# A change to a kernel

A Trainium2 kernel in raw Bass for eight cores. Each change is traced through the code before it is run; then its result is given, and at the end why.

## The inputs

From the reference program:

~~~python
kernel_name = 'mk_seq_postln_d1_jaxref_1024_14341f'
def setup_inputs(seed: int = 0):
    np.random.seed(seed)
    _w = jnp.asarray
    def _L0_attn_setup():
        import jax, jax.numpy as jnp
        import numpy as np
        B, S, H = (2, 8192, 1024)
        NUM_HEADS = 16
        HEAD_DIM = H // NUM_HEADS
        KERNEL = 7
        DILATION = 1
        SCALE = 1.0 / np.sqrt(HEAD_DIM)
        key = jax.random.key(seed)
        ks = jax.random.split(key, 9)
        init = 0.02
        return {'hidden_states': jax.random.normal(ks[0], (B, S, H), dtype=jnp.float32), 'w_q': jax.random.normal(ks[1], (H, H), dtype=jnp.float32) * init, 'b_q': jnp.zeros((H,), dtype=jnp.float32), 'w_k': jax.random.normal(ks[2], (H, H), dtype=jnp.float32) * init, 'b_k': jnp.zeros((H,), dtype=jnp.float32), 'w_v': jax.random.normal(ks[3], (H, H), dtype=jnp.float32) * init, 'b_v': jnp.zeros((H,), dtype=jnp.float32), 'w_o': jax.random.normal(ks[4], (H, H), dtype=jnp.float32) * init, 'b_o': jnp.zeros((H,), dtype=jnp.float32)}
    _L0_attn_in = _L0_attn_setup()
    def _L0_ffn_setup():
        import jax, jax.numpy as jnp
        import numpy as np
        B, T, C, E, K = (4, 4096, 1024, 8, 2)
        H = 4 * C
        key = jax.random.key(seed)
        ks = jax.random.split(key, 7)
        s = 0.02
        return {'x': jax.random.normal(ks[0], (B, T, C), jnp.float32), 'gate_w': jax.random.normal(ks[1], (C, E), jnp.float32) * s, 'gate_b': jnp.zeros((E,), jnp.float32), 'w1': jax.random.normal(ks[2], (E, C, H), jnp.float32) * s, 'b1': jnp.zeros((E, H), jnp.float32), 'w2': jax.random.normal(ks[3], (E, H, C), jnp.float32) * s, 'b2': jnp.zeros((E, C), jnp.float32)}
    _L0_ffn_in = _L0_ffn_setup()
    _d = {
        "L0_attn_hidden_states": _L0_attn_in["hidden_states"],
        "L0_attn_w_q": _L0_attn_in["w_q"],
        "L0_attn_b_q": _L0_attn_in["b_q"],
        "L0_attn_w_k": _L0_attn_in["w_k"],
        "L0_attn_b_k": _L0_attn_in["b_k"],
        "L0_attn_w_v": _L0_attn_in["w_v"],
        "L0_attn_b_v": _L0_attn_in["b_v"],
        "L0_attn_w_o": _L0_attn_in["w_o"],
        "L0_attn_b_o": _L0_attn_in["b_o"],
        "L0_ffn_gate_w": _L0_ffn_in["gate_w"],
        "L0_ffn_gate_b": _L0_ffn_in["gate_b"],
        "L0_ffn_w1": _L0_ffn_in["w1"],
        "L0_ffn_b1": _L0_ffn_in["b1"],
        "L0_ffn_w2": _L0_ffn_in["w2"],
        "L0_ffn_b2": _L0_ffn_in["b2"],
    }
    _x0 = _d["L0_attn_hidden_states"]
    _d["L0_attn_hidden_states"] = jax.random.normal(jax.random.fold_in(jax.random.key(seed), 1), (2, 8192, 1024), dtype=_x0.dtype)
    del _x0
    return _d
~~~

## The kernel

This version passes the check below. Parts that the changes do not touch are left out, as marked.

~~~python
import numpy as np
from contextlib import ExitStack
import concourse.bass as bass
import concourse.mybir as mybir
from concourse.bass_utils import run_bass_kernel_spmd
from concourse.alu_op_type import AluOpType
F32 = mybir.dt.float32
BF16 = mybir.dt.bfloat16
I32 = mybir.dt.int32
AF = mybir.ActivationFunctionType
AX = mybir.AxisListType
SEQ = 8192
D = 1024
CORE_T = 2048
NE = 8
HF = 4096
NG = 4
# ... lines 18 to 27 left out
CAP = 576
ROWS = 2048
XROWS = NE * ROWS
DMA_SEMS = ("sSET", "sSETp", "sXB0", "sXB1", "sXB2", "sXB3", "sWQA", "sWQB", "sWKA", "sWKB",
# ... lines 32 to 38 stand in the diff
        self.nc = nc
        names = list(DMA_SEMS) + ["sPE", "sACT", "sDVE", "sPL"]
        self.h = {n: stack.enter_context(nc.semaphore(n)) for n in names}
# ... lines 42 to 45 left out
    def op(self, eng, fn, waits=(), inc=None, k=1):
        ev = None
        if inc is not None:
            self.v[inc] += k
            ev = (inc, self.v[inc])
        ws = tuple(w for w in waits if w is not None)
        self.q[eng].append((fn, ws, inc, k))
        return ev
    def flush(self, name):
        q = self.q
        self.q = {e: [] for e in ENGS}
        with self.nc.Block(name) as blk:
            for eng in ENGS:
# ... lines 59 to 61 left out
                def body(engobj, ops=ops, eng=eng):
                    for fn, waits, incname, k in ops:
# ... lines 64 to 72 left out
                            inst.then_inc(self.h[incname], k)
                getattr(blk, _DEC[eng])(body)
        for n in self.v:
# ... lines 76 to 99 stand in the diff
            lambda e: e.dma_start(
                w1b[g][:].rearrange("p (c n) -> p c n", c=8),
                w1_d.ap()[e_i, :, g * GCOLS:(g + 1) * GCOLS].rearrange("(c p) n -> p c n", p=128)),
            waits=[h_ev.get((e_i - 1, g * 8 + 7))], inc="sW1_%d" % g, k=16)
    def load_w2(e_i, g):
        w2_ev[(e_i, g)] = p.op(
            "pool",
            lambda e: e.dma_start(
                w2b[g][:].rearrange("p (c n) -> p c n", c=8),
# ... lines 109 to 137 stand in the diff
        wt = [xg_ev[e_i], xt_ev.get((e_i, tt - 2))]
# ... lines 139 to 149 stand in the diff
            "dve",
            lambda e: e.tensor_copy(
                xgT[:].rearrange("p (c n) -> p c n", c=8)[:, :, tt * 128: tt * 128 + rows],
                bank.rearrange("p (c n) -> p c n", c=8)[:, :, 0:rows]),
            waits=[last, h_ev.get((e_i - 1, 31))], inc="sDVE")
    def up(e_i, j):
        g, b = j // 8, j % 2
        wm = [w1_ev[(e_i, g)]]
        if j >= 2:
            wm.append(relu_ev[(e_i, j - 2)])
        else:
            wm += [xt_ev[(e_i, tt)] for tt in range(TT + 1)]
        for k in range(8):
            for n in range(2):
                last = p.op(
# ... lines 165 to 172 left out
        h_ev[(e_i, j)] = last
        relu_ev[(e_i, j)] = p.op(
            "act",
            lambda e: e.activation(
# ... lines 177 to 189 stand in the diff
            for fs in range(2):
                if t < TT:
                    out = pY[pb][:, fs * 512: fs * 512 + 512]
# ... lines 193 to 196 left out
                last = p.op(
# ... lines 198 to 200 left out
                        w2b[g][:, (j % 8) * D + fs * 512: (j % 8) * D + fs * 512 + 512],
                        start=(j == 0), stop=(j == 31)),
                    waits=w if fs == 0 else (),
# ... lines 204 to 259 stand in the diff
        sb3 = lambda n, s, d: S3.enter_context(nc.sbuf_tensor(name + "_" + n, s, d))
        NB = 4
        xl = [sb3("x%d" % i, [128, D], F32) for i in range(NB)]
# ... lines 263 to 267 left out
        xl_ev, ga_ev, gb_ev, r2_ev, ap_ev, so_ev = ({} for _ in range(6))
        def fetch(t):
            b, par = t % NB, t % 2
            w = [ap_ev.get(t - NB), r2_ev.get(t - NB)]
            xl_ev[t] = p.op("sp", lambda e: e.dma_start(xl[b][:], x1_d.ap()[t * 128: t * 128 + 128, :]),
                            waits=w + [xl_ev.get(t - 2)], inc="sXL%d" % par, k=16)
            ga_ev[t] = p.op("pool", lambda e: e.indirect_dma_start(
                ya[b][:], None, yd_d.ap(),
                bass.IndirectOffsetOnAxis(slot[:, 2 * t: 2 * t + 1], 0)),
                waits=w + [ga_ev.get(t - 2)], inc="sGA%d" % par, k=16)
            gb_ev[t] = p.op("pool", lambda e: e.indirect_dma_start(
                yb[b][:], None, yd_d.ap(),
                bass.IndirectOffsetOnAxis(slot[:, 2 * t + 1: 2 * t + 2], 0)),
                waits=[gb_ev.get(t - 2)], inc="sGB%d" % par, k=16)
        for t in range(3):
            fetch(t)
        for t in range(16):
            b, par, s0 = t % NB, t % 2, (t % NB) * 16
            r1 = p.op("dve", lambda e, b=b, t=t: e.scalar_tensor_tensor(
# ... lines 287 to 291 left out
            for q in range(2):
                bn = p.op("dve", lambda e, b=b, q=q, s0=s0: e.bn_stats(
                    st[:, s0 + q * 6: s0 + q * 6 + 6], ya[b][:, q * 512:(q + 1) * 512]),
                    waits=[r2_ev[t]], inc="sDVE")
            ag = p.op("dve", lambda e, s0=s0: e.bn_aggr(st[:, s0 + 12: s0 + 14], st[:, s0: s0 + 12]),
                      waits=[bn], inc="sDVE")
            ln = p.op("act", lambda e, s0=s0: e.activation(
                st[:, s0 + 14: s0 + 15], st[:, s0 + 13: s0 + 14], AF.Ln, scale=1.0, bias=eps_ap),
                waits=[ag], inc="sACT")
            rs = p.op("act", lambda e, s0=s0: e.activation(
                st[:, s0 + 14: s0 + 15], st[:, s0 + 14: s0 + 15], AF.Exp, scale=-0.5),
                waits=[ln], inc="sACT")
            nm = p.op("dve", lambda e, s0=s0: e.scalar_tensor_tensor(
                st[:, s0 + 15: s0 + 16], st[:, s0 + 12: s0 + 13], -1.0, st[:, s0 + 14: s0 + 15],
                AluOpType.mult, AluOpType.mult), waits=[rs], inc="sDVE")
            ap_ev[t] = p.op("act", lambda e, b=b, par=par, s0=s0: e.activation(
                og[par][:], ya[b][:], AF.Identity, scale=st[:, s0 + 14: s0 + 15],
                bias=st[:, s0 + 15: s0 + 16]), waits=[nm, so_ev.get(t - 2)], inc="sACT")
            if t + 3 < 16:
                fetch(t + 3)
            so_ev[t] = p.op("sp", lambda e, par=par, t=t: e.dma_start(
                out_d.ap()[t * 128: t * 128 + 128, :], og[par][:]),
                waits=[ap_ev[t]], inc="sO%d" % par, k=16)
        p.op("sp", lambda e: e.nop(), waits=[("sO0", p.v["sO0"]), ("sO1", p.v["sO1"])])
# ... lines 316 to 324 stand in the diff
            sb4 = lambda n, s, d: S4.enter_context(nc.sbuf_tensor("g_" + n, s, d))
            ps4 = lambda n, s, d: S4.enter_context(nc.psum_tensor("g_" + n, s, d))
            sem = lambda n: S4.enter_context(nc.semaphore("g" + n))
# ... lines 328 to 334 left out
            b2f = sb4("b2f", [128, D], F32)
            b1 = sb4("b1", [128, 32], F32)
            cur = sb4("cur", [1, 4], I32)
            ys = sb4("ys", [128, D], F32)
# ... lines 339 to 341 left out
            fX, fW, fV, fP, fA, fD, fS, fC, fG = (sem(n) for n in ("X", "W", "V", "P", "A", "D", "S", "C", "G"))
            nc.vector.memset(xs[:], 0.0).then_inc(fD, 1)
            nc.vector.memset(ys[:], 0.0).then_inc(fD, 1)
            nc.sync.wait_ge(fD, 2)
            with nc.Fori(0, XROWS // 128) as z:
                nc.sync.dma_start(xg_d.ap()[bass.ds(z * 128, 128), :], xs[:]).then_inc(fX, 16)
                nc.sync.dma_start(yg_d.ap()[bass.ds(z * 128, 128), :], ys[:]).then_inc(fX, 16)
                nc.sync.wait_ge(fX, 32)
                nc.all_engine_barrier()
                nc.gpsimd.sem_clear(fX)
                nc.all_engine_barrier()
            for t in range(16):
                nc.gpsimd.dma_start(xs[:], v["x1_d"].ap()[t * 128:(t + 1) * 128, :]).then_inc(fG, 16)
                nc.gpsimd.wait_ge(fG, 16 + 48 * t)
                for k in range(2):
                    nc.gpsimd.indirect_dma_start(
                        xg_d.ap(), bass.IndirectOffsetOnAxis(v["slot"][:, 2 * t + k: 2 * t + k + 1], 0),
# ... lines 359 to 368 stand in the diff
            nc.all_engine_barrier()
            with nc.Fori(0, NE) as ex:
                nc.sync.dma_start(cur[0:1, 0:1], cnt_d.ap()[:, bass.ds(ex, 1)]).then_inc(fX, 16)
                nc.sync.wait_ge(fX, 16)
                nc.all_engine_barrier()
                nc.gpsimd.sem_clear(fX)
                nc.all_engine_barrier()
# ... lines 376 to 384 stand in the diff
                        nc.tensor.wait_ge(fX, 48)
                        for c in range(8):
                            tr = nc.tensor.transpose(pT[:, c * 128:(c + 1) * 128], xs[:, c * 128:(c + 1) * 128], id_bf[:])
                        tr.then_inc(fP, 1)
                        nc.scalar.wait_ge(fX, 48)
                        nc.scalar.wait_ge(fP, 1)
                        nc.scalar.copy(xT[:], pT[:]).then_inc(fA, 1)
                        for g in range(NG):
# ... lines 393 to 418 left out
                            for j in range(8):
                                nc.scalar.activation(
                                    hb[:, j * 128:(j + 1) * 128], pHg[:, j * 128:(j + 1) * 128], AF.Relu,
                                    bias=b1[:, g * 8 + j:g * 8 + j + 1], scale=1.0).then_inc(fA, 1)
# ... lines 423 to 444 left out
class Attn:
    def __init__(self, p, v, sb, ps):
# ... lines 447 to 452 left out
        self.pb = [sb("pb%d" % i, [128, D], BF16) for i in range(2)]
# ... lines 454 to 456 left out
        self.xr = [sb("xr%d" % i, [128, D], F32) for i in range(4)]
# ... lines 458 to 460 left out
        self.sm = [sb("sm%d" % i, [128, 16], F32) for i in range(2)]
        self.st = [sb("st%d" % i, [128, 20], F32) for i in range(4)]
        self.lgs = sb("lgs", [128, 16 * NE], F32)
# ... lines 464 to 470 stand in the diff
        self.pO = ps("pO", [128, 1024], F32)
        self.pj = [ps("pj%d" % i, [128, 512], F32) for i in range(2)]
        self.tr = [ps("tr%d" % i, [128, D], BF16) for i in range(2)]
# ... lines 474 to 479 left out
        self.rt_ev = None
        self.rp_ev = None
        self.tiles = []
# ... lines 483 to 500 left out
    def load_x(self, n):
        c, i, r, rows = self.tiles[n]
# ... lines 503 to 506 left out
    def x_trans(self, n):
        c, i, r, rows = self.tiles[n]
        b, k = n % 4, self.tr_bank()
        id_bf = self.v["id_bf"]
        for d in range(8):
            ev = self.p.op(
# ... lines 513 to 527 left out
    def qk(self, c, w, j):
# ... lines 529 to 532 left out
        for d in range(8):
            ev = self.p.op(
# ... lines 535 to 543 left out
        self.qk_ev[(c, w, j)] = self.pj_free[k] = self.p.op(
            "act", lambda e: e.activation(self.qkT[w][c % 2][:, j * WC: j * WC + n], self.pj[k][:, 0:n],
                                          AF.Identity, bias=self.v["bqk"][:, w * 8 + j: w * 8 + j + 1],
                                          scale=1.0),
            waits=we, inc="sACT")
    def v_win(self, b):
# ... lines 550 to 554 left out
        for d in range(8):
            for h in range(2):
                ev = self.p.op(
# ... lines 558 to 566 left out
    def scores(self, u):
# ... lines 568 to 571 left out
        for d in range(8):
            for b in range(2):
                off = d * WC + row0(2 * u + b) - row0(CHUNKS[c][0])
                for h in range(2):
                    ev = p.op(
# ... lines 577 to 641 left out
    def o_trans(self, u):
        k = self.tr_bank()
        for d in range(8):
            ev = self.p.op(
# ... lines 646 to 660 left out
        src = self.tr[k][:].rearrange("p (d n) -> p d n", d=8)
        dst = self.oT[:].rearrange("p (d n) -> p d n", d=8)
        first = segs[0][0]
        last = segs[-1][0] + segs[-1][2] - 1
# ... lines 665 to 674 left out
    def value_bias(self):
        p, v = self.p, self.v
        for f in range(2):
            k = self.pj_bank()
            for part in range(2):
                for d in range(8):
                    ev = p.op(
# ... lines 682 to 699 left out
    def o_proj(self, t):
        p = self.p
        b, st = t % 4, self.st[t % 4]
        xr = self.xr[b]
# ... lines 704 to 706 left out
        for f in range(2):
            k = self.pj_bank()
            for d in range(8):
                ev = p.op(
# ... lines 711 to 716 left out
            a = self.pj_free[k] = p.op(
                "dve", lambda e, f=f, k=k: e.tensor_add(xr[:, f * 512: f * 512 + 512], self.pj[k][:],
                                                        xr[:, f * 512: f * 512 + 512]),
                waits=[ev, self.xa_ev[t]], inc="sDVE")
            bn.append(p.op("dve", lambda e, f=f: e.bn_stats(st[:, f * 6: f * 6 + 6],
                                                            xr[:, f * 512: f * 512 + 512]),
                           waits=[a, self.ap_ev.get(t - 4)], inc="sDVE"))
        self.bn_ev[t] = bn[1]
    def norm(self, t, cast):
        p = self.p
        b, st = t % 4, self.st[t % 4]
        xr = self.xr[b]
        ag = p.op("dve", lambda e: e.bn_aggr(st[:, 12:14], st[:, 0:12]), waits=[self.bn_ev[t]], inc="sDVE")
        ln = p.op("act", lambda e: e.activation(st[:, 14:15], st[:, 13:14], AF.Ln, scale=1.0, bias=self.v["eps"]),
                  waits=[ag], inc="sACT")
        rs = p.op("act", lambda e: e.activation(st[:, 14:15], st[:, 14:15], AF.Exp, scale=-0.5),
                  waits=[ln], inc="sACT")
        nm = p.op("dve", lambda e: e.scalar_tensor_tensor(
            st[:, 15:16], st[:, 12:13], -1.0, st[:, 14:15], AluOpType.mult, AluOpType.mult),
            waits=[rs], inc="sDVE")
# ... lines 737 to 745 stand in the diff
            inc="sDVE" if cast == "dve" else "sPL")
    def gate(self, t):
        p = self.p
        k = self.tr_bank()
        for d in range(8):
            ev = p.op(
# ... lines 752 to 757 left out
        self.x1_ev[t] = self.tr_free[k] = p.op(
            "act", lambda e, k=k: e.copy(x1T[:], self.tr[k][:]), waits=[ev, self.g_pe.get(t - 2)], inc="sACT")
    def logits(self, t):
# ... lines 761 to 763 left out
        for d in range(8):
            ev = p.op(
# ... lines 766 to 774 left out
    def route_masks(self, t0, n):
        p = self.p
        dv = lambda fn, w: p.op("dve", fn, waits=w, inc="sDVE")
# ... lines 778 to 780 left out
        rs = [self.rs[:, i * 4: i * 4 + n] for i in range(6)]
# ... lines 782 to 791 left out
        e = dv(lambda e: e.scalar_tensor_tensor(rw[2], rw[1], self.v["neg"], lg, AluOpType.mult, AluOpType.add), [e])
# ... lines 793 to 816 left out
    def route_slots(self, t0, n):
        p = self.p
        dv = lambda fn, w: p.op("dve", fn, waits=w, inc="sDVE")
        g3 = lambda ap: ap.rearrange("p (g e) -> p g e", e=NE)
        rw = [g3(self.rw[:, i * 32: i * 32 + n * NE]) for i in range(8)]
        rs = [self.rs[:, i * 4: i * 4 + n] for i in range(6)]
        sl = self.v["slot"][:].rearrange("p (t k) -> p t k", k=2)
# ... lines 824 to 827 left out
        s_ev = dv(lambda e: e.reduce_max(sl[:, t0:t0 + n, 1], rw[7], axis=AX.X), [e, f])
        for t in range(t0, t0 + n):
            for q in range(2):
                self.sc_ev[t] = p.op(
# ... lines 832 to 835 left out
                    waits=[s_ev, self.cb_ev[t], self.v["z_done"][0]], inc="sSC%d" % (t % 8), k=16)
        for g in range(n):
            self.ms_ev = dv(lambda e, g=g: e.tensor_add(self.msum[:], self.msum[:],
                                                        self.msk[:, (t0 + g) * NE:(t0 + g + 1) * NE]),
                            [self.rp_ev, self.ms_ev])
        d_ev = dv(lambda e: e.tensor_sub(rs[2], rs[1], rs[0]), [self.mk_ev])
        x_ev = p.op("act", lambda e: e.activation(rs[3], rs[2], AF.Exp), waits=[d_ev], inc="sACT")
# ... lines 843 to 853 stand in the diff
                 waits=[ev, self.rt_ev], inc="sDVE")
        p.op("dve", lambda e: e.tensor_copy(cnts[:, 0:8], self.rw[:, 0:8]), waits=[f], inc="sDVE")
# ... lines 856 to 867 stand in the diff
    wA = v["wA"]
    def load_w(key, i, src, sem, c0, c1):
        w_ev[key] = p.op("pool", lambda e: e.dma_start(
            wA[i][:].rearrange("p (c n) -> p c n", c=8)[:, :, c0:c1],
            src.ap().rearrange("(c p) n -> p c n", p=128)[:, :, c0:c1]), inc=sem, k=16)
    a.ms_ev = p.op("dve", lambda e: e.tensor_scalar(a.msum[:], v["consts"][:, 12:20], 1.0 / 128, None, AluOpType.mult),
                   waits=[v["ev_setup"]], inc="sDVE")
    a.rt_ev = None
# ... lines 876 to 902 left out
    for c, w0, s0, s1 in ((1, 1, 0, 2), (2, 0, 3, 6), (3, 0, 7, 10), (4, 0, 11, 14)):
# ... lines 904 to 981 left out
    p.op("pool", lambda e: e.nop(), waits=[("sSC%d" % i, p.v["sSC%d" % i]) for i in range(8)])
    p.op("sp", lambda e: e.nop(), waits=[("sX1S%d" % i, p.v["sX1S%d" % i]) for i in range(4)])
    p.flush("attention")
def zero_lists(p, v, waits):
    z = p.op("dve", lambda e: e.memset(v["zz"][:], 0.0), inc="sDVE")
    for ex in range(NE):
        zdst = v["xg_d"].ap()[ex * ROWS: ex * ROWS + CAP, :].rearrange("r n -> (r n)").rearrange(
            "(p r c) -> p r c", p=128, c=512)
        ev = p.op("sp", lambda e, zdst=zdst: e.dma_start(
# ... lines 991 to 996 stand in the diff
    wq_d = nc.dram_tensor("wq", [D, D], F32, kind="ExternalInput")
    wk_d = nc.dram_tensor("wk", [D, D], F32, kind="ExternalInput")
    wv_d = nc.dram_tensor("wv", [D, D], F32, kind="ExternalInput")
    wo_d = nc.dram_tensor("wo", [D, D], F32, kind="ExternalInput")
    w1_d = nc.dram_tensor("w1", [NE, D, HF], F32, kind="ExternalInput")
    w2_d = nc.dram_tensor("w2", [NE, HF, D], F32, kind="ExternalInput")
# ... lines 1003 to 1005 left out
    bv_d = nc.dram_tensor("bv_pc", [128, 8], F32, kind="ExternalInput")
    bo_d = nc.dram_tensor("bo", [1, D], F32, kind="ExternalInput")
    gb_d = nc.dram_tensor("gb", [1, NE], F32, kind="ExternalInput")
# ... lines 1009 to 1019 stand in the diff
    with ExitStack() as S0:
# ... lines 1021 to 1034 stand in the diff
            with ExitStack() as SA:
                sb = lambda n, s, d: SA.enter_context(nc.sbuf_tensor("a_" + n, s, d))
                ps = lambda n, s, d: SA.enter_context(nc.psum_tensor("a_" + n, s, d))
                masks = sb("masks", [128, 3 * 64], F32)
# ... lines 1039 to 1050 left out
                    ev_setup = p.op("sp", lambda e, dst=dst, src=src: e.dma_start(dst, src), inc="sSET", k=16)
                for dst, src in ((id_bf[:], ident_d.ap()), (gwb[:], gw_d.ap()), (rt[:], rt_d.ap())):
                    ev_setup_p = p.op("pool", lambda e, dst=dst, src=src: e.dma_start(dst, src),
                                      inc="sSETp", k=16)
# ... lines 1055 to 1060 stand in the diff
                e2 = p.op("dve", lambda e: e.tensor_sub(bvr[:], bv[:], r8(bvw[0])[:, :, 0]), waits=[e1], inc="sDVE")
                bvw_ev = p.op("dve", lambda e: e.tensor_copy(r8(bvw[1]), bc8(bvr[:])), waits=[e2], inc="sDVE")
# ... lines 1063 to 1069 stand in the diff
    return nc
def _make_masks(chunk):
    i = np.arange(128)[:, None]
# ... lines 1073 to 1075 left out
    last = band & ((w <= 60) | (i < 64)) if chunk == 3 else band
    return np.concatenate([np.where(m, 0.0, NEG) for m in (first, band, last)], axis=1).astype(np.float32)
def kernel(L0_attn_hidden_states, L0_attn_w_q, L0_attn_b_q, L0_attn_w_k, L0_attn_b_k,
           L0_attn_w_v, L0_attn_b_v, L0_attn_w_o, L0_attn_b_o, L0_ffn_gate_w,
           L0_ffn_gate_b, L0_ffn_w1, L0_ffn_b1, L0_ffn_w2, L0_ffn_b2):
    f32 = np.float32
    arr = lambda a: np.ascontiguousarray(np.asarray(a, dtype=f32))
    x = arr(L0_attn_hidden_states).reshape(16384, D)
# ... lines 1084 to 1090 stand in the diff
    consts[:, 12:20] = np.arange(8) * float(ROWS)
    rt = np.ones((128, 256), dtype=f32)
    rt[:, 0:128] = np.triu(rt[:, 0:128], 1)
# ... lines 1094 to 1102 left out
    for c in range(8):
        batch, chunk = c // 4, c % 4
        r0 = batch * SEQ + chunk * CORE_T
# ... lines 1106 to 1119 left out
~~~

## The check

Each version is built for the chip and then run in the instruction-level simulator with its race detector on. The run must end, and the outputs must be finite and agree with the reference within bounds. A version can fail by a data race, a semaphore race, a deadlock, NaN or inf, wrong values, a read of memory that it has not written, or a refusal by the build. The simulator fills memory that was never written with NaN and refuses most reads of bytes that still belong to an earlier tile.

## Change 1, to the kernel above

~~~diff
--- before.py
+++ after.py
@@ -32,7 +32,8 @@
             "sWV", "sWO", "sXR0", "sXR1", "sXR2", "sXR3", "sZ",
             "sX1S0", "sX1S1", "sX1S2", "sX1S3", "sSC0", "sSC1", "sSC2", "sSC3", "sSC4", "sSC5", "sSC6", "sSC7",
             "sW1_0", "sW1_1", "sW1_2", "sW1_3", "sW2_0", "sW2_1", "sW2_2", "sW2_3",
-            "sXG", "sB2", "sYS0", "sYS1", "sXL0", "sXL1", "sGA0", "sGA1", "sGB0", "sGB1",
+            "sXG", "sB2", "sYS0", "sYS1", "sYS2", "sYS3", "sYS4", "sG0", "sG1", "sG2", "sG3", "sG4",
+            "sLI", "sLS", "sLL", "sXL0", "sXL1", "sGA0", "sGA1", "sGB0", "sGB1",
             "sO0", "sO1")
 class Prog:
     def __init__(self, nc, stack):
@@ -76,24 +77,35 @@
             if n not in DMA_SEMS:
                 self.floor[n] = self.v[n]
 def emit_experts(nc, p, S2, v, w1_ev):
-    w1_d, w2_d, b2_d, xg_d, yd_d = v["w1_d"], v["w2_d"], v["b2_d"], v["xg_d"], v["yd_d"]
-    id_bf, b1pc = v["id_bf"], v["b1pc"]
+    w1_d, w2_d, b2_d, xg_d, out_d, l_d = v["w1_d"], v["w2_d"], v["b2_d"], v["xg_d"], v["out_d"], v["l_d"]
+    id_bf, b1pc, eps = v["id_bf"], v["b1pc"], v["eps"]
     HC = CAP // 2
     sb2 = lambda n, s, d: S2.enter_context(nc.sbuf_tensor("m_" + n, s, d))
     ps2 = lambda n, s, d: S2.enter_context(nc.psum_tensor("m_" + n, s, d))
+    TT = CAP // 128
+    REM = CAP - TT * 128
     w1b = v["wA"]
     w2b = [sb2("w2b%d" % i, [128, 8 * D], BF16) for i in range(NG)]
     hT = sb2("hT", [128, 32 * CAP], BF16)
-    xgs = sb2("xgs", [128, 5 * D], BF16)
+    xgs = sb2("xgs", [128, TT * D + 512], BF16)
     xgT = sb2("xgT", [128, 8 * CAP], BF16)
-    ysb = [sb2("ysb%d" % i, [128, D], F32) for i in range(2)]
+    zb = [sb2("z%d" % i, [128, D if i < TT else 512], F32) for i in range(TT + 1)]
     b2f = sb2("b2f", [128, D], F32)
-    b2h = sb2("b2h", [128, 512], F32)
+    lst = sb2("lst", [128, NE * (TT + 1) * 4], I32)
+    oms = sb2("oms", [128, NE * (TT + 1)], F32)
+    rix = sb2("rix", [128, NE], I32)
+    fst = sb2("fst", [128, (TT + 1) * 20], F32)
     pH = [ps2("pH%d" % i, [128, 1024], F32) for i in range(2)]
     pY = [ps2("pY%d" % i, [128, 1024], F32) for i in range(2)]
-    TT = CAP // 128
-    REM = CAP - TT * 128
-    w2_ev, h_ev, relu_ev, y_ev, xg_ev, xt_ev, ev_ev, st_ev, b2_ev, tr_ev = ({} for _ in range(10))
+    lst4 = lst[:].rearrange("p (e t n) -> p e t n", e=NE, t=TT + 1)
+    lsf4 = lst[:].bitcast(F32).rearrange("p (e t n) -> p e t n", e=NE, t=TT + 1)
+    w2_ev, h_ev, relu_ev, y_ev, xg_ev, xt_ev, b2_ev, tr_ev = ({} for _ in range(8))
+    g_ev, mix_ev, z_ev, ms_ev, ap_ev, st_ev = ({} for _ in range(6))
+    limits = {}
+    def limit(e, n):
+        if n not in limits:
+            limits[n] = e.to_reg(n)
+        return limits[n]
     def load_w1(e_i, g):
         w1_ev[(e_i, g)] = p.op(
             "pool",
@@ -109,29 +121,104 @@
                 w2_d.ap()[e_i, g * GCOLS:(g + 1) * GCOLS, :].rearrange("(c p) n -> p c n", p=128)),
             waits=[y_ev.get((e_i - 1, TT, g))], inc="sW2_%d" % g, k=16)
     def load_xg(e_i):
-        prev = [tr_ev.get((e_i - 1, TT))]
         p.op("sp",
              lambda e: e.dma_start(
                  xgs[:, 0:TT * D].rearrange("p (t n) -> p t n", t=TT),
                  xg_d.ap()[e_i * ROWS: e_i * ROWS + TT * 128, :].rearrange("(t p) n -> p t n", p=128)),
-             waits=prev, inc="sXG", k=16)
-        xg_ev[e_i] = p.op(
-            "sp",
-            lambda e: e.dma_start(
-                xgs[0:REM, TT * D:(TT + 1) * D],
-                xg_d.ap()[e_i * ROWS + TT * 128: e_i * ROWS + CAP, :]),
-            waits=(), inc="sXG", k=16)
+             waits=[tr_ev.get((e_i - 1, TT))], inc="sXG", k=16)
+        for h in range(2):
+            xg_ev[e_i] = p.op(
+                "sp",
+                lambda e, h=h: e.dma_start(
+                    xgs[h * 64: h * 64 + REM, TT * D: TT * D + 512],
+                    xg_d.ap()[e_i * ROWS + TT * 128: e_i * ROWS + CAP, h * 512: h * 512 + 512]),
+                waits=(), inc="sXG", k=16)
     def load_b2(e_i):
-        pv = [ev_ev.get((e_i - 1, TT))]
-        row = b2_d.ap()[e_i:e_i + 1, :]
-        p.op("sp", lambda e: e.dma_start(b2f[:], row.to_broadcast([128, D])),
-             waits=pv, inc="sB2", k=16)
-        for q in range(2):
-            b2_ev[e_i] = p.op(
-                "sp",
-                lambda e, q=q: e.dma_start(b2h[q * 64:(q + 1) * 64, :],
-                                           row[:, q * 512:(q + 1) * 512].to_broadcast([64, 512])),
-                waits=(), inc="sB2", k=16)
+        b2_ev[e_i] = p.op("sp", lambda e: e.dma_start(b2f[:], b2_d.ap()[e_i:e_i + 1, :].to_broadcast([128, D])),
+                          waits=[mix_ev.get((e_i - 1, i)) for i in (TT, TT - 1)], inc="sB2", k=16)
+    def scatter_lists():
+        for t in range(16):
+            for k in range(2):
+                ev = p.op("pool", lambda e, t=t, k=k: e.indirect_dma_start(
+                    l_d.ap(), bass.IndirectOffsetOnAxis(v["slot"][:, 2 * t + k: 2 * t + k + 1], 0),
+                    v["rec"][:, (2 * t + k) * 4: (2 * t + k) * 4 + 4], None),
+                    waits=[("sLI", p.v["sLI"])], inc="sLS", k=16)
+        return ev
+    def load_lists(scattered):
+        for e_i in range(NE):
+            p.op("sp", lambda e, e_i=e_i: e.dma_start(
+                lst4[:, e_i, 0:TT, :],
+                l_d.ap()[e_i * ROWS: e_i * ROWS + TT * 128, :].rearrange("(t p) n -> p t n", p=128)),
+                waits=[scattered], inc="sLL", k=16)
+            for h in range(2):
+                ev = p.op("sp", lambda e, e_i=e_i, h=h: e.dma_start(
+                    lst4[h * 64: h * 64 + REM, e_i, TT, :],
+                    l_d.ap()[e_i * ROWS + TT * 128: e_i * ROWS + CAP, :]), waits=(), inc="sLL", k=16)
+        o = p.op("dve", lambda e: e.tensor_scalar(
+            oms[:].rearrange("p (e t) -> p e t", e=NE), lsf4[:, :, :, 2], -1.0, 1.0, AluOpType.mult, AluOpType.add),
+            waits=[ev], inc="sDVE")
+        r = p.op("dve", lambda e: e.tensor_scalar(
+            rix[:], lst4[:, :, TT, 0], 2.0, v["half"], AluOpType.mult, AluOpType.add),
+            waits=[ev], inc="sDVE")
+        return [ev, r, o]
+    def index(e_i, t):
+        if t < TT:
+            return out_d.ap(), lst4[:, e_i, t, 0:1], CORE_T - 1
+        return out_d.ap().rearrange("r (h n) -> (r h) n", h=2), rix[:, e_i: e_i + 1], 2 * CORE_T - 1
+    def fetch(e_i, t):
+        src, ix, top = index(e_i, t)
+        g_ev[(e_i, t)] = p.op(
+            "pool", lambda e: e.indirect_dma_start(
+                zb[t][:], None, src, bass.IndirectOffsetOnAxis(ix, 0), bounds_check=limit(e, top), oob_is_err=False),
+            waits=lists + [st_ev.get((e_i - 1, i)) for i in range(TT + 1)], inc="sG%d" % t, k=16)
+    def store(e_i, t):
+        dst, ix, top = index(e_i, t)
+        st_ev[(e_i, t)] = p.op(
+            "pool", lambda e: e.indirect_dma_start(
+                dst, bass.IndirectOffsetOnAxis(ix, 0), zb[t][:], None, bounds_check=limit(e, top), oob_is_err=False),
+            waits=[ap_ev[(e_i, t)]], inc="sYS%d" % t, k=16)
+    def mix(e_i, t):
+        z = zb[t]
+        parts = [(0, 128, 0, D)] if t < TT else [(h * 64, h * 64 + 64, h * 512, h * 512 + 512) for h in range(2)]
+        for r0, r1, c0, c1 in parts:
+            w = lsf4[r0:r1, e_i, t, 1:2]
+            mix_ev[(e_i, t)] = p.op(
+                "dve", lambda e, w=w, r0=r0, r1=r1, c0=c0, c1=c1: e.scalar_tensor_tensor(
+                    z[r0:r1, 0:c1 - c0], b2f[r0:r1, c0:c1], w, z[r0:r1, 0:c1 - c0], AluOpType.mult, AluOpType.add),
+                waits=[g_ev[(e_i, t)], b2_ev[e_i]], inc="sDVE")
+    def add_y(e_i, t):
+        z, pb, n = zb[t], pY[t % 2], D if t < TT else 512
+        c = lambda i, k=1, r0=0, r1=128: fst[r0:r1, t * 20 + i: t * 20 + i + k]
+        w, s = lsf4[:, e_i, t, 1:2], lsf4[:, e_i, t, 2:3]
+        dv = lambda fn, waits: p.op("dve", fn, waits=waits, inc="sDVE")
+        a = z_ev[(e_i, t)] = dv(lambda e: e.scalar_tensor_tensor(z[:], pb[:, 0:n], w, z[:], AluOpType.mult, AluOpType.add),
+                                [y_ev[(e_i, t, NG - 1)], mix_ev[(e_i, t)]])
+        for q in range(n // 512):
+            b = dv(lambda e, q=q: e.bn_stats(c(6 * q, 6), z[:, q * 512: q * 512 + 512]),
+                   [a, ap_ev.get((e_i - 1, t))])
+        m = dv(lambda e: e.bn_aggr(c(12, 2), c(0, 6 * (n // 512))), [b])
+        if t < TT:
+            ms_ev[(e_i, t)] = dv(lambda e: e.scalar_tensor_tensor(
+                c(16), c(12), -1.0, s, AluOpType.mult, AluOpType.mult), [m])
+        else:
+            x1 = dv(lambda e: e.tensor_copy(c(6, 2, 0, 64), c(12, 2, 64, 128)), [m])
+            x2 = dv(lambda e: e.tensor_copy(c(6, 2, 64, 128), c(12, 2, 0, 64)), [m])
+            s2 = dv(lambda e: e.tensor_add(c(8, 2), c(12, 2), c(6, 2)), [x1, x2])
+            d1 = dv(lambda e: e.tensor_sub(c(10), c(12), c(6)), [x1, x2])
+            d2 = dv(lambda e: e.scalar_tensor_tensor(c(11), c(10), 0.5, c(10), AluOpType.mult, AluOpType.mult), [d1])
+            dv(lambda e: e.tensor_add(c(13), c(9), c(11)), [s2, d2])
+            ms_ev[(e_i, t)] = dv(lambda e: e.scalar_tensor_tensor(
+                c(16), c(8), -0.5, s, AluOpType.mult, AluOpType.mult), [s2])
+    def finish(e_i, t):
+        z = zb[t]
+        c = lambda i: fst[:, t * 20 + i: t * 20 + i + 1]
+        s, o = lsf4[:, e_i, t, 2:3], oms[:, e_i * (TT + 1) + t: e_i * (TT + 1) + t + 1]
+        ac = lambda fn, waits: p.op("act", fn, waits=waits, inc="sACT")
+        l = ac(lambda e: e.activation(c(14), c(13), AF.Ln, scale=1.0 if t < TT else 0.5, bias=eps), [ms_ev[(e_i, t)]])
+        r = ac(lambda e: e.activation(c(14), c(14), AF.Exp, scale=-0.5), [l])
+        k = ac(lambda e: e.activation(c(15), c(14), AF.Identity, scale=s, bias=o), [r])
+        b = ac(lambda e: e.activation(c(17), c(16), AF.Identity, scale=c(15)), [k])
+        ap_ev[(e_i, t)] = ac(lambda e: e.activation(z[:], z[:], AF.Identity, scale=c(15), bias=c(17)), [b])
     def gather_T(e_i, tt):
         rows = 128 if tt < TT else REM
         bank = pH[tt % 2][:, 0:512].bitcast(BF16)
@@ -139,11 +226,15 @@
         if tt < 2:
             wt += [relu_ev.get((e_i - 1, 30 + tt)), h_ev.get((e_i - 1, 31))]
         for c in range(8):
+            if tt < TT:
+                src, idn = xgs[:, tt * D + c * 128: tt * D + c * 128 + 128], id_bf[:]
+            else:
+                h = c // 4
+                src = xgs[h * 64: h * 64 + 64, TT * D + (c % 4) * 128: TT * D + (c % 4) * 128 + 128]
+                idn = id_bf[h * 64: h * 64 + 64, h * 64: h * 64 + 64]
             last = p.op(
                 "pe",
-                lambda e, c=c: e.transpose(bank[:, c * 128: c * 128 + rows],
-                                           xgs[0:rows, tt * D + c * 128: tt * D + c * 128 + 128],
-                                           id_bf[0:rows, 0:rows]),
+                lambda e, c=c, src=src, idn=idn: e.transpose(bank[:, c * 128: c * 128 + rows], src, idn),
                 waits=wt if c == 0 else (), inc="sPE" if c == 7 else None)
         tr_ev[(e_i, tt)] = last
         xt_ev[(e_i, tt)] = p.op(
@@ -177,13 +268,11 @@
                 hT[:, j * CAP:(j + 1) * CAP].rearrange("p (n c) -> p n c", n=2),
                 pH[b][:].rearrange("p (n c) -> p n c", n=2)[:, :, 0:HC],
                 AF.Relu, bias=b1pc[:, e_i * 32 + j: e_i * 32 + j + 1], scale=1.0),
-            waits=[last, y_ev.get((e_i - 1, TT, 3))], inc="sACT")
+            waits=[last, y_ev.get((e_i - 1, TT, NG - 1))], inc="sACT")
     def down(e_i, t):
         pb = t % 2
-        n_ev = 5 * e_i + t
-        ys = n_ev % 2
         wm = [relu_ev[(e_i, 31)],
-              ev_ev.get((e_i, t - 2)) if t >= 2 else ev_ev.get((e_i - 1, TT if t == 0 else TT - 1))]
+              z_ev.get((e_i, t - 2)) if t >= 2 else z_ev.get((e_i - 1, TT if t == 0 else TT - 1))]
         for j in range(32):
             g = j // 8
             w = (wm if j == 0 else []) + ([w2_ev[(e_i, g)]] if j % 8 == 0 else [])
@@ -204,56 +293,55 @@
                     inc="sPE" if (fs == 1 and j % 8 == 7) else None)
             if j % 8 == 7:
                 y_ev[(e_i, t, g)] = last
-        wd = [last, b2_ev[e_i], st_ev.get(n_ev - 2)]
-        if t < TT:
-            ev_ev[(e_i, t)] = p.op(
-                "dve",
-                lambda e: e.tensor_add(ysb[ys][:], pY[pb][:], b2f[:]),
-                waits=wd, inc="sDVE")
-            st_ev[n_ev] = p.op(
-                "sp",
-                lambda e: e.dma_start(
-                    yd_d.ap()[e_i * CAP + t * 128: e_i * CAP + t * 128 + 128, :], ysb[ys][:]),
-                waits=[ev_ev[(e_i, t)]], inc="sYS%d" % ys, k=16)
-        else:
-            ev_ev[(e_i, t)] = p.op(
-                "dve",
-                lambda e: e.tensor_add(ysb[ys][:, 0:512], pY[pb][:, 0:512], b2h[:]),
-                waits=wd, inc="sDVE")
-            for q in range(2):
-                st_ev[n_ev] = p.op(
-                    "sp",
-                    lambda e, q=q: e.dma_start(
-                        yd_d.ap()[e_i * CAP + TT * 128:(e_i + 1) * CAP, q * 512:(q + 1) * 512],
-                        ysb[ys][q * 64:(q + 1) * 64, 0:512]),
-                    waits=[ev_ev[(e_i, t)]], inc="sYS%d" % ys, k=16)
     load_xg(0)
     load_b2(0)
     for g in range(NG):
         if (0, g) not in w1_ev:
             load_w1(0, g)
-    for g in range(NG):
-        load_w2(0, g)
     for tt in range(TT + 1):
         gather_T(0, tt)
+    lists = None
     for e_i in range(NE):
         nxt = e_i + 1 < NE
         if nxt:
             load_xg(e_i + 1)
         for j in range(32):
             up(e_i, j)
-        if nxt:
-            for g in range(NG):
-                load_w1(e_i + 1, g)
+            if j == 3:
+                if e_i == 0:
+                    scattered = scatter_lists()
+                    load_w2(0, 0)
+                    load_w2(0, 1)
+                    lists = load_lists(scattered)
+                else:
+                    finish(e_i - 1, TT)
+                    store(e_i - 1, TT)
+                    load_w2(e_i, 1)
+                for t in range(TT + 1):
+                    fetch(e_i, t)
+                load_w2(e_i, 2)
+                load_w2(e_i, 3)
+            if nxt and j % 8 == 7:
+                load_w1(e_i + 1, j // 8)
         for t in range(TT + 1):
+            mix(e_i, t)
+        for t in range(TT):
             down(e_i, t)
+            add_y(e_i, t)
+            finish(e_i, t)
+            store(e_i, t)
             if nxt:
                 gather_T(e_i + 1, t)
         if nxt:
             load_b2(e_i + 1)
-            for g in range(NG):
-                load_w2(e_i + 1, g)
-    p.op("sp", lambda e: e.nop(), waits=[("sYS0", p.v["sYS0"]), ("sYS1", p.v["sYS1"])])
+        down(e_i, TT)
+        add_y(e_i, TT)
+        if nxt:
+            gather_T(e_i + 1, TT)
+            load_w2(e_i + 1, 0)
+    finish(NE - 1, TT)
+    store(NE - 1, TT)
+    p.op("pool", lambda e: e.nop(), waits=[("sYS%d" % i, p.v["sYS%d" % i]) for i in range(TT + 1)])
     p.flush("experts")
 def emit_combine(nc, p, x1_d, yd_d, out_d, slot, cw, scr, consts, name):
     with ExitStack() as S3:
@@ -316,9 +404,8 @@
         p.flush(name)
 def emit_general(nc, p, v):
     w1_d, w2_d, b2_d, b1_d = v["w1_d"], v["w2_d"], v["b2_d"], v["b1pc_d"]
-    xg_d, yd_d, yg_d, cnts, id_bf, cnt_d = (v[n] for n in ("xg_d", "yd_d", "yg_d", "cnts", "id_bf", "cnt_d"))
+    xg_d, yg_d, cnts, id_bf, cnt_d = (v[n] for n in ("xg_d", "yg_d", "cnts", "id_bf", "cnt_d"))
     why = "a count of at most ROWS tokens"
-    base = CAP // 128 * 128
     most = nc.values_load(cnts[0:1, 8:9], min_val=0, max_val=ROWS, skip_runtime_bounds_check_because=why)
     with nc.If(most > CAP):
         with ExitStack() as S4:
@@ -359,10 +446,7 @@
                         xs[:], None).then_inc(fG, 16)
                 nc.gpsimd.wait_ge(fG, 48 + 48 * t)
             nc.sync.dma_start(cnt_d.ap(), cnts[0:1, 0:NE]).then_inc(fX, 16)
-            for e_i in range(NE):
-                nc.sync.dma_start(yg_d.ap()[e_i * ROWS: e_i * ROWS + CAP, :],
-                                  yd_d.ap()[e_i * CAP:(e_i + 1) * CAP, :]).then_inc(fX, 16)
-            nc.sync.wait_ge(fX, 16 + 16 * NE)
+            nc.sync.wait_ge(fX, 16)
             nc.all_engine_barrier()
             for f in (fX, fD):
                 nc.gpsimd.sem_clear(f)
@@ -376,9 +460,9 @@
                 n_e = nc.values_load(cur[0:1, 0:1], min_val=0, max_val=ROWS,
                                      skip_runtime_bounds_check_because=why)
                 nc.all_engine_barrier()
-                with nc.If(n_e > CAP):
-                    with nc.Fori(0, (ROWS - base) // 128) as i:
-                        r0 = ex * ROWS + i * 128 + base
+                with nc.If(n_e > 0):
+                    with nc.Fori(0, ROWS // 128) as i:
+                        r0 = ex * ROWS + i * 128
                         nc.sync.dma_start(xs[:], xg_d.ap()[bass.ds(r0, 128), :]).then_inc(fX, 16)
                         nc.sync.dma_start(b2f[:], b2_d.ap()[bass.ds(ex, 1), :].to_broadcast([128, D])).then_inc(fX, 16)
                         nc.sync.dma_start(b1[:], b1_d.ap()[:, bass.ds(ex * 32, 32)]).then_inc(fX, 16)
@@ -464,7 +548,6 @@
         self.rw = sb("rw", [128, 8 * 32], F32)
         self.rs = sb("rs", [128, 6 * 4], F32)
         self.rank8 = sb("rank8", [128, 32], F32)
-        self.slf = sb("slf", [128, 32], F32)
         self.msk = sb("msk", [128, 16 * NE], BF16)
         self.msum = sb("msum", [128, NE], BF16)
         self.pS = ps("pS", [128, 1024], F32)
@@ -737,9 +820,10 @@
         self.ap_ev[t] = p.op(
             "act", lambda e: e.activation(xr[:], xr[:], AF.Identity, scale=st[:, 14:15], bias=st[:, 15:16]),
             waits=[nm], inc="sACT")
-        self.xs_ev[t] = p.op(
-            "sp", lambda e: e.dma_start(self.v["x1_d"].ap()[t * 128: t * 128 + 128, :], xr[:]),
-            waits=[self.ap_ev[t]], inc="sX1S%d" % b, k=16)
+        for dst in (self.v["x1_d"], self.v["out_d"]):
+            self.xs_ev[t] = p.op(
+                "sp", lambda e, dst=dst: e.dma_start(dst.ap()[t * 128: t * 128 + 128, :], xr[:]),
+                waits=[self.ap_ev[t]], inc="sX1S%d" % b, k=16)
         self.cb_ev[t] = p.op(
             cast, lambda e: e.tensor_copy(self.x1b[t % 8][:], xr[:]),
             waits=[self.ap_ev[t], self.sc_ev.get(t - 8), self.x1_pe.get(t - 8)],
@@ -843,11 +927,16 @@
         c3 = self.v["cw"][:].rearrange("p (t k) -> p t k", k=2)
         e = dv(lambda e: e.tensor_single_scalar(rs[4], rs[3], 1.0, AluOpType.add), [x_ev])
         c_ev = dv(lambda e: e.reciprocal(c3[:, t0:t0 + n, 0], rs[4]), [e])
-        self.rt_ev = dv(lambda e: e.tensor_mul(c3[:, t0:t0 + n, 1], rs[3], c3[:, t0:t0 + n, 0]), [c_ev])
+        self.rt_ev = c_ev = dv(lambda e: e.tensor_mul(c3[:, t0:t0 + n, 1], rs[3], c3[:, t0:t0 + n, 0]), [c_ev])
+        rec = self.v["rec"][:].bitcast(F32).rearrange("p (t k n) -> p t k n", k=2, n=4)[:, t0:t0 + n]
+        s0, s1 = sl[:, t0:t0 + n, 0], sl[:, t0:t0 + n, 1]
+        dv(lambda e: e.tensor_copy(rec[:, :, :, 1], c3[:, t0:t0 + n]), [c_ev])
+        dv(lambda e: e.tensor_tensor(rec[:, :, 0, 2], s0, s1, AluOpType.is_gt), [s_ev])
+        dv(lambda e: e.tensor_tensor(rec[:, :, 1, 2], s0, s1, AluOpType.is_lt), [s_ev])
     def counts(self):
         p = self.p
         k = self.pj_bank()
-        cnts, cslot = self.v["cnts"], self.v["cslot"]
+        cnts = self.v["cnts"]
         ev = p.op("pe", lambda e: e.matmul(self.pj[k][:, 0:8], self.v["rt"][:, 128:256], self.msum[:],
                                            start=True, stop=True), waits=[self.ms_ev, self.pj_free[k]], inc="sPE")
         f = p.op("dve", lambda e: e.tensor_sub(self.rw[:, 0:8], self.pj[k][:, 0:8], self.v["consts"][:, 12:20]),
@@ -856,12 +945,6 @@
         c = p.op("dve", lambda e: e.reduce_max(self.rs[:, 0:1], self.rw[:, 0:8], axis=AX.X),
                  waits=[f], inc="sDVE")
         p.op("dve", lambda e: e.tensor_copy(cnts[:, 8:9], self.rs[:, 0:1]), waits=[c], inc="sDVE")
-        c = p.op("dve", lambda e: e.scalar_tensor_tensor(
-            self.slf[:], self.rank8[:], float(ROWS - CAP), self.v["slot"][:], AluOpType.mult, AluOpType.add),
-            waits=[self.rt_ev], inc="sDVE")
-        p.op("dve", lambda e: e.tensor_scalar(
-            cslot[:], self.slf[:], -8.0 * (ROWS - CAP), float(NE * CAP - 1),
-            AluOpType.add, AluOpType.min), waits=[c], inc="sDVE")
 def emit_attention(p, v, sb, ps):
     a = Attn(p, v, sb, ps)
     w_ev = v["w_ev"]
@@ -991,6 +1074,15 @@
             zdst, v["zz"][:].unsqueeze(1).to_broadcast([128, CAP * D // 65536, 512])),
             waits=[z] + waits, inc="sZ", k=16)
     v["z_done"].append(ev)
+    f = p.op("dve", lambda e: e.memset(v["far"][:], 1 << 20), inc="sDVE")
+    for ex in range(NE):
+        ev = p.op("sp", lambda e, ex=ex: e.dma_start(
+            v["l_d"].ap()[ex * ROWS: ex * ROWS + 640, :].rearrange("(p r) n -> p (r n)", p=128), v["far"][:]),
+            waits=[f], inc="sLI", k=16)
+    rec = v["rec"][:].rearrange("p (t k n) -> p t k n", k=2, n=4)
+    m = p.op("dve", lambda e: e.memset(v["rec"][:], 0), inc="sDVE")
+    for k in range(2):
+        p.op("dve", lambda e, k=k: e.tensor_copy(rec[:, :, k, 0], v["tokf"]), waits=[m], inc="sDVE")
 def build_nc():
     nc = bass.Bass("TRN2", target_bir_lowering=False)
     xh_d = nc.dram_tensor("xh", [CORE_T + 6, D], F32, kind="ExternalInput")
@@ -1009,11 +1101,11 @@
     b2_d = nc.dram_tensor("b2", [NE, D], F32, kind="ExternalInput")
     rt_d = nc.dram_tensor("rt", [128, 256], F32, kind="ExternalInput")
     masks_d = nc.dram_tensor("masks", [128, 3 * 64], F32, kind="ExternalInput")
-    consts_d = nc.dram_tensor("consts", [128, 24], F32, kind="ExternalInput")
+    consts_d = nc.dram_tensor("consts", [128, 44], F32, kind="ExternalInput")
     ident_d = nc.dram_tensor("ident", [128, 128], F32, kind="ExternalInput")
     out_d = nc.dram_tensor("out", [CORE_T, D], F32, kind="ExternalOutput")
     xg_d = nc.dram_tensor("xg", [XROWS, D], BF16)
-    yd_d = nc.dram_tensor("yd", [NE * CAP, D], F32)
+    l_d = nc.dram_tensor("ld", [XROWS, 4], I32)
     yg_d = nc.dram_tensor("yg", [XROWS, D], F32)
     x1_d = nc.dram_tensor("x1d", [CORE_T, D], F32)
     cnt_d = nc.dram_tensor("cntd", [1, NE], I32)
@@ -1021,14 +1113,14 @@
         sbp = lambda n, s, d: S0.enter_context(nc.sbuf_tensor("s_" + n, s, d))
         p = Prog(nc, S0)
         id_bf = sbp("id_bf", [128, 128], BF16)
-        consts = sbp("consts", [128, 24], F32)
+        consts = sbp("consts", [128, 44], F32)
         b1pc = sbp("b1pc", [128, NE * 32], F32)
         slot = sbp("slot", [128, 32], I32)
-        cslot = sbp("cslot", [128, 32], I32)
+        rec = sbp("rec", [128, 128], I32)
         cw = sbp("cw", [128, 32], F32)
         cnts = sbp("cnts", [128, 16], I32)
         scr = sbp("scr", [128, 16], F32)
-        eps, neg = consts[:, 0:1], consts[:, 1:2]
+        eps, neg, tokf, half = consts[:, 0:1], consts[:, 1:2], consts[:, 24:40], consts[:, 40:41]
         w_ev, w1_ev = {}, {}
         with ExitStack() as SW:
             wA = [SW.enter_context(nc.sbuf_tensor("s_wA%d" % i, [128, 8 * D], BF16)) for i in range(4)]
@@ -1055,6 +1147,7 @@
                 bvr = sb("bvr", [128, 8], F32)
                 bvw = [sb("bvw%d" % i, [128, D], BF16) for i in range(2)]
                 z_done = []
+                far = sb("far", [128, 20], I32)
                 bc8 = lambda ap: ap.unsqueeze(2).to_broadcast([128, 8, 128])
                 r8 = lambda t: t[:].rearrange("p (d n) -> p d n", d=8)
                 e1 = p.op("dve", lambda e: e.tensor_copy(r8(bvw[0]), bc8(bv[:])), waits=[ev_setup], inc="sDVE")
@@ -1063,7 +1156,6 @@
                 emit_attention(p, locals(), sb, ps)
             with ExitStack() as S2:
                 emit_experts(nc, p, S2, locals(), w1_ev)
-        emit_combine(nc, p, x1_d, yd_d, out_d, cslot, cw, scr, consts, "cmb")
         emit_general(nc, p, locals())
         p.op("sp", lambda e: e.nop(), waits=[("sO0", p.v["sO0"]), ("sO1", p.v["sO1"])])
         p.flush("fin")
@@ -1084,7 +1176,9 @@
     gw_r = arr(arr(L0_ffn_gate_w).reshape(8, 128, 8).transpose(1, 0, 2).reshape(128, 64))
     b1_pc = arr(arr(L0_ffn_b1).reshape(8, 32, 128).transpose(2, 0, 1).reshape(128, 256))
     heads = lambda a: arr(a.reshape(-1, 8, 2, 64).transpose(0, 2, 1, 3).reshape(-1, D))
-    consts = np.zeros((128, 24), dtype=f32)
+    consts = np.zeros((128, 44), dtype=f32)
+    consts[:, 24:40] = np.arange(16)[None, :] * 128 + np.arange(128)[:, None]
+    consts[:, 40] = np.arange(128) // 64
     consts[:, 0] = 1e-5
     consts[:, 1] = NEG
     consts[:, 4:12] = 8.0 - np.arange(8)
~~~

### Trace

1. Hunks in order.
- `DMA_SEMS`: adds sYS2-4, sG0-4, sLI, sLS, sLL.
- `emit_experts` head: `xgs` shrinks to `TT*D+512`; `zb`, `lst`, `oms`, `rix`, `fst` replace `ysb`, `b2h`.
- `load_xg`: the 64-row tail is split into two partition halves. `load_b2` keeps one DMA. New: `scatter_lists`, `load_lists`, `fetch`, `store`, `mix`, `add_y`, `finish`.
- `gather_T`: tail transposes read partitions 0-63 or 64-127.
- `up`: wait key `NG - 1`. `down`: waits `z_ev`; its evacuation goes.
- Main loop reordered; the final wait moves to pool.
- `emit_general`: no `yd_d` copy; recomputes from row 0.
- `Attn`: `slf`, `cslot` go; `xr` is also stored to `out_d`; `rec` fields are filled.
- `zero_lists`: fills `l_d` with `1 << 20`, sets up `rec`.
- `build_nc` and host: `consts` 44 wide, `l_d`, `far`; the `emit_combine` call "cmb" goes.

2. Numbers: TT = 4, REM = 64. `lst` has 160 columns, `fst` 100. `l_d` is filled for 640 rows per expert: 5 rows × 4 words = 20 per partition, matching `far` [128, 20]. The reads reach row 575, all written.

3. Space in the expert phase, per partition: `wA` 65536, `w2b` 65536, `hT` 36864, `xgs` 9216, `xgT` 9216, `zb` 18432, `b2f` 4096, `lst`+`oms`+`rix`+`fst` 1232, persistent tensors about 2400. The total is about 212530 bytes, against roughly 208 KiB = 212992 usable per the Trainium skill, "SBUF — State Buffer". Persistent tensors exactly: 256+176+1024+128+512+128+64+64 = 2352, so the total is 212480, which is a few hundred bytes under before padding. The old total: `xgs` 10240, `ysb` 8192, `b2h` 2048, about 204000. Each small tensor here is a multiple of 16 bytes, and the builder's padding is not printed. Space is tight but fits on the printed figures.

4. PSUM in the new tail transposes, `gather_T(e, 4)`: `bank = pH[0][:, 0:512].bitcast(BF16)`, one 2 KiB bank. For c = 0..3 `src` and `idn` sit on partitions 0-63, and for c = 4..7 on partitions 64-127. Outputs are `bank[:, c*128 : c*128+64]`, all 128 partitions, all in the same bank. Only `c == 0` carries waits, so c = 3 (row tile 0) and c = 4 (row tile 64) follow back to back. Can two row tiles write one bank at once? The Trainium skill, "PSUM — Partial Sum Buffer", states that different row tiles cannot access the same bank at the same time, that software must synchronise them, and that two such TensorE writes into one bank × quadrant raise the collision. Before the change all eight used `xgs[0:rows]` and `id_bf[0:rows, 0:rows]`, a single row tile. No line separates c = 3 from c = 4. This is a PSUM bank conflict, met in the prologue `gather_T(0, 4)`, before any other new expert code.

5. Earlier, in attention: `rec` column 0 is written after the memset (`waits=[m]`). Columns 1 and 2 in `route_slots` wait on `c_ev` and `s_ev`, later sDVE counts if `zero_lists` is emitted first; that call is left out. `sl[..., 0]` is written in lines left out. `scatter_lists` reads `rec` in the next block, after the flush. The two `xr` stores share sX1S with the event at the full count, and the final nop waits for all of them. `far` is read by DMAs with no wait on sLI inside the attention block, and its bytes are reused in the expert phase. `z_done` is recorded before those DMAs; whether the block end drains them is not printed.

6. Shared DMA semaphores. sXG gets 48 per expert and `xg_ev` is the full count. `load_xg(e+1)` first waits `tr_ev[(e, TT)]`, which now exists at emission (prologue, or the end of expert e-1's loop body), and the SP queue holds the two later DMAs behind that wait. sLS is waited at 512 and sLL at 384, both totals. sG t and sYS t carry one DMA per expert, each gated by the previous round. No wait can be met by mixed increments.

7. `out_d` read-modify-write. `fetch(e, t)` waits on all five `st_ev[(e-1, i)]`; `store(e-1, TT)` is emitted just before at j = 3. Within expert e, `store(e, 0)` follows `ap_ev`, `add_y(e,0)` and all five `mix` ops, which wait on every sG, so the fetches end before any store. The five stores of one expert hit distinct token rows; padded indices 1048576 (2097152+ for the tail) exceed the bound and are skipped.

8. Skipped rows: at e = 0 an expert holds about 512 of 576 rows, so padded rows of `zb` are never written by the fetch, and no memset of `zb` is printed. `mix(0, t)` reads `z` whole. That is a read of unwritten or foreign bytes unless the skipped gather counts as a write; the Trainium skill does not say. It comes after step 4.

9. Tail statistics. `ms_ev` is the last DVE op, waiting only on `[s2]`; the `c(13)` add precedes it, and `finish` reads `c(13)` after `ms_ev`, whose count also covers the earlier increment. The `c(13)` write overwrites what x1, x2 and s2 read, ordered by `[s2, d2]`. The variance is 0.5·(v1+v2+0.5·d²), correct for two halves. The copies between partition halves have a single input.

10. Values in `finish`: k = s·rstd + (1−s) in `c(15)`; `c(16)` = −mean·s; `c(17)` = `c(16)`·k = −mean·rstd for s = 1, 0 for s = 0. The flag is set for the larger slot, which is the later expert. The `z` total is x1 + Σ w(b2 + y), so the arithmetic holds. ACT ops are chained by waits; `Ln` after `ms_ev` follows `bn_stats`, which waits on `ap_ev[(e-1,t)]`.

11. Deadlock check. The pool order at j = 3 of expert e is store(e-1,TT), w2(e,1), fetches, w2 2 and 3, then `load_w1(e+1, 0)`, which waits on `h_ev[(e,7)]`. For that PE waits on the pool only for w1(e), issued earlier. `load_b2(e+1)` waits on `mix`, which waits on fetches behind SP `load_lists`; `load_xg(1)` ahead of it waits only on the prologue. `down(e, t)` waits on `z_ev`, on DVE before `gather_T(e+1, t)`'s copy. That copy waits on transposes that need `relu_ev[(e, 30+tt)]`, already done. No cycle appears.

12. Ranking. The same-bank transposes from two row tiles occur on every schedule, in the prologue, with no wait between them, and come first. The read of never-filled `zb` rows follows and would be the failure if the conflict went unflagged. The SBUF margin of a few hundred bytes is a smaller build risk. The forecast is a PSUM bank conflict, a data race.

Verdict before the run: it fails with a data race (chance of passing: 17 in 100).

### Result

The version failed with a data race.

~~~text
PsumBankConflict: PSUM bank conflict (core 0): PE WRITE(m_pH0) and the earlier PE WRITE(m_pH0) both use PSUM bank 0, partitions 0-31, and nothing orders them: the earlier instruction is PE instruction #3402 and engine PE is only synchronized with PE instructions through #3390. PSUM collision: two Tensor Engine matmuls from different row tiles (stationary operands at SBUF partitions 0 and 64, tiling mode 64x128) write the same PSUM bank quadrant (partitions 0-127 and 0-127) without ordering. The PE array runs different row tiles of one tiling mode concurrently; on trn2 this is NRT error 1004 (PSUM_COLLISION) at 4 or more fp32 columns per matmul and silently wrong sums at 1-2 columns.
Prior Instruction I-5293 :  PE Matmult out=[dt.bfloat16@m_pH0_set+384:[[2048, 128], [1, 64]]] in=[dt.bfloat16@s_id_bf_set:[[128, 64], [1, 64]], dt.bfloat16@m_xgs_set+4480:[[4608, 64], [1, 128]]] start_tensor_calc=True stop_tensor_calc=True is_transpose=True tile_size=(64, 128) tile_position=(0, 0) 
Current Instruction I-5294 :  PE Matmult out=[dt.bfloat16@m_pH0_set+512:[[2048, 128], [1, 64]]] in=[dt.bfloat16@s_id_bf_set+8256:[[128, 64], [1, 64]], dt.bfloat16@m_xgs_set+299008:[[4608, 64], [1, 128]]] start_tensor_calc=True stop_tensor_calc=True is_transpose=True tile_size=(64, 128) tile_position=(64, 0) 
~~~

## Trying a fix

Step 4 found this fault. PE #3402 (I-5293, output offset 384, c = 3, row tile 0) and I-5294 (offset 512, c = 4, row tile 64) write bank 0 of `m_pH0`; PE is synchronized only through #3390. The repair makes c = 4 wait for c = 3's completion, leaving the copy's single-bank layout unchanged.

~~~diff
--- before.py
+++ after.py
@@ -236,5 +236,6 @@
                 "pe",
                 lambda e, c=c, src=src, idn=idn: e.transpose(bank[:, c * 128: c * 128 + rows], src, idn),
-                waits=wt if c == 0 else (), inc="sPE" if c == 7 else None)
+                waits=wt if c == 0 else ([last] if tt == TT and c == 4 else ()),
+                inc="sPE" if c == 7 or (tt == TT and c == 3) else None)
         tr_ev[(e_i, tt)] = last
         xt_ev[(e_i, tt)] = p.op(
~~~

The increment of c = 3 completes before c = 4 starts, and matmuls complete in order, so all four row-tile-0 writes precede the other tile's. One sPE count per tail gather is added, and events carry computed totals, so later waits move with it. No cycle or space is added. The main remaining risk is step 8: rows of `zb` that the bounded gather skips may count as unwritten when `mix` reads them. Chance of passing: 66 in 100.

The patched version produced NaN or inf.

~~~text
NonfiniteError: m_z3 has 31744 nan elements, 24.21875%
~~~

### A second try, on top of the first

The first fault is gone and the one it hid, found in step 8, now shows: 31744 NaN elements of `m_z3` are 31 rows of 1024, or 24.21875% of 128 rows. `fetch` skips rows whose index is still `1 << 20`, past `CORE_T - 1`, so those rows keep the NaN of unwritten memory, and `mix` and `add_y` compute on all rows. The change set this off by replacing `ysb`, written whole, with `zb`, filled only where a token exists. The same applies to every `zb`, the tail included. This repair gives each `zb` finite contents once, before its first `fetch`. Skipped rows are never stored, and later experts only rework finite values there. The memset also waits for the sLI total.

~~~diff
--- before.py
+++ after.py
@@ -303,4 +303,7 @@
         gather_T(0, tt)
     lists = None
+    for z in zb:
+        zeroed = p.op("dve", lambda e, z=z: e.memset(z[:], 0.0),
+                      waits=[("sLI", p.v["sLI"])], inc="sDVE")
     for e_i in range(NE):
         nxt = e_i + 1 < NE
@@ -314,5 +317,5 @@
                     load_w2(0, 0)
                     load_w2(0, 1)
-                    lists = load_lists(scattered)
+                    lists = load_lists(scattered) + [zeroed]
                 else:
                     finish(e_i - 1, TT)
~~~

Five memsets precede the list arithmetic on DVE, and every `fetch` waits for the last, so no gather writes a tile before it is zeroed. Skipped rows start at 0; their weight and flag are the tiny float of the bits `1 << 20`, so the factor stays near 1 and variance 0 is held by `eps`. No space is added. The sLI wait depends only on DMAs already issued. Code past the first expert is still unproved by a run. Chance of passing: 77 in 100.

The patched version passed the check.

The run confirms the order between c = 3 and c = 4 and the finite start of the `zb` tiles; the patched version was not run on a chip. Both faults are cured. Given up is the overlap of the tail's two row tiles. The memset's wait for sLI was not tested alone. "`ysb`, written whole" is false for the tail, which wrote `ysb[ys][:, 0:512]`, the part then stored.

## Why change 1 failed

The rule is in the message and in the Trainium skill, "PSUM — Partial Sum Buffer": different row tiles may not write one bank at the same time, and software must order them. Before the change, `xgs[0:rows]` and `id_bf[0:rows, 0:rows]` kept all eight tail transposes in one row tile. A chip would be harmed too: the same page reports error 1004 or silently wrong sums for such writes (not run here).

The second fault has its own rule: a gather with a bounds check and `oob_is_err=False` fills the rows whose index is in range and leaves the others as they were, so a tile that is later computed on whole needs defined contents first.

The trace in hindsight. One phrase of step 4 is false: the conflict does not come "before any other new expert code", because the split tail loads of `load_xg(0)` are new and `gather_T` waits for them through `xg_ev`. Steps 4 and 8 decided the case: the first run bore out step 4, and the second bore out step 8's second fault, in the order that step 12 gives. The sums recount: step 3 gives 212480 of about 212,800 bytes, step 6 gives 48, 512 and 384. The build accepted the kernel, which settles the space doubt of step 3. The 31 unfilled rows in the fourth tile mean 481 tokens for that expert, near step 8's estimate of about 512. Step 5 rested on left-out lines (the `zero_lists` call among them), and step 3 on unprinted padding.

To carry over. When a change moves matmul or transpose operands of fewer than 128 rows to a different SBUF start partition, list each instruction's row tile and output bank. Two row tiles of one tiling mode must not write one bank × quadrant unordered: give them separate banks, or keep to one row tile, or put a wait or an explicit drain between them. Where a gather may skip rows that later code computes on, give those rows finite contents first.
